# A change to a kernel

A Trainium2 kernel in raw Bass. Each change is traced through the code before it is run; then its result is given, and at the end why.

## The inputs

From the reference program:

~~~python
kernel_name = 'mk_decoder_preln_d2_seqx_r4_7f3829'
~~~

The reference program's inputs, by name, type and shape:

~~~text
x: float32 [2, 1024, 256]
ctx_1024: float32 [2, 77, 256]
mask_1x1xSxS2_ik0: int32 [1, 1, 1024, 77]
L0_attn_Wq: float32 [256, 256]
L0_attn_bq: float32 [256]
L0_attn_Wk: float32 [256, 256]
L0_attn_bk: float32 [256]
L0_attn_Wv: float32 [256, 256]
L0_attn_bv: float32 [256]
L0_attn_Wo: float32 [256, 256]
L0_attn_bo: float32 [256]
L0_xattn_fm_w: float32 [16, 16]
L0_xattn_fm_b: float32 [16]
L0_xattn_fc_w: float32 [256, 512]
L0_xattn_fc_b: float32 [256]
L0_ffn_signatures_raw: float32 [64, 256]
L0_ffn_knot_values: float32 [8]
L0_ffn_temperature: float32 [1]
L0_ffn_compress_w1: float32 [256, 64]
L0_ffn_compress_b1: float32 [64]
L0_ffn_compress_w2: float32 [64, 2]
L0_ffn_compress_b2: float32 [2]
L0_ffn_spline_w1: float32 [64, 2, 16]
L0_ffn_spline_b1: float32 [64, 16]
L0_ffn_spline_w2: float32 [64, 16, 1]
L0_ffn_spline_b2: float32 [64, 1]
L0_ffn_directions: float32 [64, 256]
L0_ffn_norm_gamma: float32 [256]
L0_ffn_norm_beta: float32 [256]
L0_ffn_output_scale: float32 [1]
L1_attn_w_attn: float32 [256, 768]
L1_attn_b_attn: float32 [768]
L1_attn_w_proj: float32 [256, 256]
L1_attn_b_proj: float32 [256]
L1_xattn_wq: float32 [256, 256]
L1_xattn_bq: float32 [256]
L1_xattn_wk: float32 [256, 256]
L1_xattn_bk: float32 [256]
L1_xattn_wv: float32 [256, 256]
L1_xattn_bv: float32 [256]
L1_xattn_wo: float32 [256, 256]
L1_xattn_bo: float32 [256]
L1_ffn_gate_w: float32 [16, 256]
L1_ffn_Wg: float32 [16, 256, 128]
L1_ffn_Wu: float32 [16, 256, 128]
L1_ffn_Wd: float32 [16, 128, 256]
L1_ffn_sg: float32 [256, 128]
L1_ffn_su: float32 [256, 128]
L1_ffn_sd: float32 [128, 256]
~~~

## The kernel

This version passes the check below. Parts that the changes do not touch are left out, as marked.

~~~python
from contextlib import ExitStack
import numpy as np
import concourse.bass as bass
from concourse import mybir
BATCH, SEQ, D = 2, 1024, 256
CTX = 77
HEADS, HD = 16, 16
P = 128
TILES = SEQ // P
DC = D // P
GROUPS = 4
HPG = HEADS // GROUPS
STRIP = 32
HALF_HEADS = P // HD
SPAN = 512
SPANS = SEQ // SPAN
TPS = SPAN // P
PARTS = 3
KSTACK = 6 * HD
EXPERTS, TOPK, INNER = 16, 4, 128
# ... lines 21 to 39 left out
DIVIDE_LAG = 2
TURN_LAG = {"b": 4, "e": 5}
SUMS_LAG = 4
UNIT_TILES = 2
UNIT_STEPS = 3
DISPATCH_START, COMBINE_START, COMBINE_LAG = 13, 12, 2
# ... lines 46 to 58 stand in the diff
AX = mybir.AxisListType
Q_PARTS = (0, 1, 2, 0, 1, 0)
K_PARTS = (0, 0, 0, 1, 1, 2)
CONSTS = {}
_at = 0
for _name, _width in (("ident", P), ("causal01", P), ("headmask", HALF_HEADS), ("sign", 1), ("iota8", 8), ("iota16", EXPERTS),
                      ("tile_ids", ROUTED_UNITS * UNIT_TILES), ("tile_ends", TILES), ("rows_out", TILES * TOPK), ("before", EXPERTS * EXPERTS),
# ... lines 66 to 70 left out
def constants():
    c = np.zeros((P, CONST_COLS), np.float32)
    def put(name, value):
        at, width = CONSTS[name]
# ... lines 75 to 93 left out
        self.sem, self.value = sem, 0
# ... lines 95 to 101 left out
        self.sem, self.value = sem, 0
# ... lines 103 to 107 left out
class Turns:
# ... lines 109 to 113 left out
        for _ in range(n):
# ... lines 115 to 119 left out
    def bank(self, k):
        return self.psum[:, self.places[k][0], :]
    def vacant(self, k):
        i, before, _ = self.places[k]
        return self.emptied[i], before
    def fills(self, k):
        return self.filled[self.places[k][0]], 1
    def full(self, k):
        i, _, before = self.places[k]
        return self.filled[i], before + 1
    def empties(self, k):
        return self.emptied[self.places[k][0]], 1
    def empty(self, k):
        i, before, _ = self.places[k]
        return self.emptied[i], before + 1
def pause(steps):
    for _ in range(steps):
        yield
def drain(stage):
    for _ in stage:
# ... lines 140 to 144 left out
    for n, _ in enumerate(main):
# ... lines 146 to 152 left out
def build(nc, A, out):
    with ExitStack() as ctx:
        def sb(name, shape, dt=F32):
            return ctx.enter_context(nc.sbuf_tensor(name, shape, dt))
        def sem(name):
            return ctx.enter_context(nc.semaphore(name))
        def carve(region, at, n, dt=F32):
            view = region[:, at:at + n]
            return view if dt is F32 else view.bitcast(dt)
# ... lines 162 to 164 left out
        HT = [sb(f"HT{b}", [P, DC, SEQ]) for b in range(BATCH)]
        stack_area = sb("stack_area", [P, 8192])
        area = [sb(f"area{b}", [P, 9728]) for b in range(BATCH)]
        work = [sb(f"work{i}", [P, SPAN]) for i in range(8)]
        W1 = sb("W1", [P, 2048])
# ... lines 170 to 192 left out
        def const(name):
            at, width = CONSTS[name]
# ... lines 195 to 197 left out
        ident = const("ident")
# ... lines 199 to 219 left out
        STACK_ORDER = [("a", b, g) for b in range(BATCH) for g in range(GROUPS)] + [("d", b, g) for b in range(BATCH) for g in range(GROUPS)]
# ... lines 221 to 242 left out
        wgu = [carve(area[c], 3792, EXPERTS * D) for c in range(DC)]
        wgu_shared = [carve(area[c], 7888, D) for c in range(DC)]
# ... lines 245 to 249 left out
        def routing_memory(b):
            m, at = Routing(), [TILES * ROW]
# ... lines 252 to 264 left out
            m.slot_tile = take(TILES * TOPK, I32)
            m.slot_f, m.row_f = take(TILES * TOPK), take(ROUTED_UNITS * UNIT_TILES)
            m.tiles, m.first, m.end = [take(EXPERTS) for _ in range(3)]
            m.expert = take(ROUTED_UNITS * UNIT_TILES)
            m.offset = take(ROUTED_UNITS * UNIT_TILES, I32)
            m.out_row = take(ROUTED_UNITS * UNIT_TILES, I32)
            m.is_k = take(TILES * TOPK * EXPERTS).rearrange("p (t k e) -> p t k e", t=TILES, k=TOPK)
            m.of_k = H[b][:, 4:6, :].rearrange("p a d -> p (a d)").rearrange("p (t k e) -> p t k e", t=TILES, k=TOPK)
            m.wide = H[b][:, 0:3, :].rearrange("p a d -> p (a d)")
            return m
        routing = [routing_memory(b) for b in range(BATCH)]
        rows_dram = [nc.dram_tensor(f"rows_by_slot{b}", (SLOTS, ROW), F32, kind="Internal").ap() for b in range(BATCH)]
# ... lines 277 to 291 stand in the diff
            m, at = Spline(), [0]
            def take(n):
                at[0] += n
                return carve(area[b], at[0] - n, n)
            m.S = take(TILES * GATE_COLS).rearrange("p (t n) -> p t n", t=TILES)
            m.cs, m.ts, m.zc = m.S[:, :, 0:CLUSTERS], m.S[:, :, CLUSTERS:CLUSTERS + TILES_FFN], m.S[:, :, CLUSTERS + TILES_FFN:]
            v8 = [take(TILES * 8).rearrange("p (t n) -> p t n", t=TILES) for _ in range(8)]
# ... lines 299 to 336 left out
        rows_set, maxima_done, weighted_done = sem("rows_set"), sem("maxima_done"), sem("weighted_done")
        values_zeroed = sem("values_zeroed")
        earlier_set, ones_bf_set, chosen_done, slots_done, experts_done = [sem(n) for n in ("earlier_set", "ones_bf_set", "chosen_done", "slots_done", "experts_done")]
        unused_stored = Landing(sem("unused_stored"))
        dispatched = [Landing(sem(f"dispatched{b}")) for b in range(BATCH)]
        unit_landed = [Landing(sem(f"unit{n}_landed")) for n in range(ROW_SLOTS)]
# ... lines 343 to 348 stand in the diff
        def turns(banks, n, signalled=None):
            return Turns(psum, filled, emptied, counts, banks, n, signalled)
        MAIN_T, MAIN_S, SIDE = (0, 1), (2, 3), (6, 7)
        u_ln, u_feat, u_state, u_scores, u_heads, u_out, u_features, u_ctx, u_ctx_turn, u_ctx_sum, u_ctx_out = ({} for _ in range(11))
        u_gates, u_onehot, u_qk, u_v, u_keys, u_route = ({} for _ in range(6))
        for b, t, s, o in ((0, MAIN_T, MAIN_S, (5,)), (1, SIDE, SIDE, (6,))):
            u_ln["a", b], u_feat[b], u_state[b] = turns(t, 4), turns(s, 16), turns(o, 7)
        def plan_heads(b):
            u_scores["a", b] = turns(MAIN_S, 32)
            u_heads["a", b] = [turns((4 + c,), 2 * GROUPS, range(1, 2 * GROUPS, 2)) for c in range(SPANS)]
# ... lines 359 to 411 left out
        UNITS = SHARED_UNITS + ROUTED_UNITS
        FIRST_ROUTED, FIRST_SHARED = (SHARED_UNITS, 0), (0, ROUTED_UNITS)
        def is_routed(b, n):
            return 0 <= n - FIRST_ROUTED[b] < ROUTED_UNITS
        def out_slot(b, routed):
            n = b * ROUTED_UNITS + routed
            return n % OUT_SLOTS, n // OUT_SLOTS
# ... lines 419 to 426 stand in the diff
        LN_AT = {phase: n for n, phase in enumerate("abcdef")}
        SIDE_WORK = (6, 7)
        def in_order(e):
            other = e["linear_inputs"](1)
            advance(e["linear_inputs"](0), other, INPUTS_LEAD)
# ... lines 432 to 463 left out
            for n, _ in enumerate(e["experts"](0)):
                next(other, None)
                next(other, None)
                if FIRST_ROUTED[0] + UNIT_STEPS <= n < DISPATCH_START:
# ... lines 468 to 470 left out
            for n, _ in enumerate(e["experts"](1)):
                next(results, None)
                if n % 2 == 0:
                    next(results, None)
                if n >= COMBINE_START:
                    next(other, None)
# ... lines 477 to 482 stand in the diff
                    t, c = 2 * pair + q // 2, q % 2
                    done = pe.transpose(u.bank(k)[:, q * P:(q + 1) * P], src[:, t, c * P:(c + 1) * P], ident)
                done.then_inc(*u.fills(k))
            def normalise(b, phase):
                u = u_ln[phase, b]
# ... lines 488 to 490 left out
                for pair in range(TILES // 2):
                    pe.wait_ge(ln_h[b], TILES * LN_AT[phase] + 2 * pair + 2)
                    pe.wait_ge(*u.vacant(pair))
                    turn_pair(u, pair, routing[b].rows if phase == "f" else H[b], pair)
                    yield
            def linear_inputs(b):
# ... lines 497 to 499 left out
                for k in range(2 * DC * SPANS):
# ... lines 501 to 503 left out
                    pe.wait_ge(*feat.vacant(2 * k))
# ... lines 505 to 507 left out
                    done.then_inc(*feat.fills(2 * k))
# ... lines 509 to 511 left out
                    pe.wait_ge(*feat.vacant(2 * k + 1))
                    for c in range(DC):
                        done = pe.matmul(feat.bank(2 * k + 1), HT[b][:, c, t * P:(t + 1) * P], w_attn0[:, c, D:3 * D], start=c == 0, stop=c == DC - 1)
                    done.then_inc(*feat.fills(2 * k + 1))
# ... lines 516 to 519 left out
                for c in range(TILES - 1):
                    pe.wait_ge(tok_done[b], c + 1)
                    pe.wait_ge(*state.vacant(c))
# ... lines 523 to 526 left out
                    done.then_inc(*state.fills(c))
                    yield from pause(2)
            def head_turn(b, u, k, o):
                pe.wait_ge(*u.vacant(k))
                for t in range(TPS):
                    done = pe.transpose(u.bank(k)[:, t * P:(t + 1) * P], o[:, t * P:(t + 1) * P], ident)
                done.then_inc(*u.fills(k))
            def linear_heads(b):
                score, heads, state = u_scores["a", b], u_heads["a", b], u_state[b]
                for g in range(GROUPS):
                    slot = slot_of["a", b, g]
                    stack = stacks[slot]
                    for n in range(TILES + HEADS_LAG):
                        if n < TILES:
# ... lines 541 to 543 left out
                            pe.wait_ge(*score.vacant(k))
# ... lines 545 to 547 left out
                            done.then_inc(*score.fills(k))
                        if n >= HEADS_LAG:
# ... lines 550 to 552 left out
                            if q == 0:
                                pe.wait_ge(*heads[c].vacant(2 * g))
# ... lines 555 to 571 left out
            def project(b, u, first, chunks, weight, ready):
                for pair in range(TILES // 2):
                    k = first + pair
                    ready(pair)
                    pe.wait_ge(*u.vacant(k))
# ... lines 577 to 611 left out
            def feature_inputs(b):
# ... lines 613 to 625 left out
                for g in range(GROUPS):
                    done = pe.matmul(u.bank(v)[0:CTX, g * P:(g + 1) * P], ctx_t[:, b, g // 2, :], fmbd[:, g % 2, :], start=g == 0, stop=True,
                                     skip_group_check=True)
                done.then_inc(*u.fills(v))
                pe.wait_ge(*u.vacant(k))
                for g in range(GROUPS):
                    done = pe.matmul(u.bank(k)[:, g * CTX:(g + 1) * CTX], fmbd[:, g % 2, :], ctx_t[:, b, g // 2, :], start=g == 0, stop=True,
                                     skip_group_check=True)
                done.then_inc(*u.fills(k))
                yield from pause(3)
            def context(b, phase):
                masked, at = phase == "e", BATCH * (phase == "e") + b
# ... lines 638 to 652 left out
                for n in range(len(items) + sums_lag):
# ... lines 654 to 671 left out
                    if n >= sums_lag and (n - sums_lag) % TPS == TPS - 1:
                        i = n - sums_lag
                        c, g, _ = items[i]
# ... lines 675 to 741 left out
            def maxima():
                u = u_max
                pe.wait_ge(masks_cast, 3)
                for n in range(len(GROUP_ORDER) + 1):
                    for i, (j, t, half) in enumerate(MAX_BLOCKS):
                        if n < len(GROUP_ORDER):
                            k, slot = max_turn(n, i), slot_of[("d", *GROUP_ORDER[n])]
                            stack, cols = stacks[slot], min(t + 1 - half * TPS, TPS) * P
# ... lines 750 to 754 left out
                            if half == t // TPS:
                                done = pe.matmul(u.bank(k)[:, cols - P:cols], ident_bf[:, :], mask_qk_bf[:, :], start=False, stop=True,
                                                 skip_group_check=True)
# ... lines 758 to 767 left out
            def weighted():
                def values(count):
# ... lines 770 to 773 left out
                    if kb == 0:
                        pe.wait_ge(*heads.vacant(0))
# ... lines 776 to 785 left out
                for count in range(blocks + 4):
# ... lines 787 to 797 left out
                    for j in range(HPG):
                        if count < blocks:
                            k, cols = HPG * block + j, SPAN - off
                            pe.wait_ge(*u.vacant(k))
# ... lines 802 to 805 left out
                            done.then_inc(*u.fills(k))
# ... lines 807 to 817 left out
            def masked_inputs(b):
# ... lines 819 to 821 left out
                for k in range(DC * SPANS):
# ... lines 823 to 825 left out
                    pe.wait_ge(*u.vacant(k))
                    for c in range(DC):
                        done = pe.matmul(u.bank(k), w_x[:, c, m * P:(m + 1) * P], HT[b][:, c, n * SPAN:(n + 1) * SPAN], start=c == 0, stop=c == DC - 1)
                    done.then_inc(*u.fills(k))
                    yield
                for m in range(DC):
                    k = 4 + m
                    pe.wait_ge(*u.vacant(k))
                    for c in range(DC):
                        done = pe.matmul(u.bank(k)[:, 0:CTX], w_x[:, c, D + m * P:D + (m + 1) * P], ctx_t[:, b, c, :], start=c == 0, stop=c == DC - 1)
                    done.then_inc(*u.fills(k))
                pe.wait_ge(*u.vacant(6))
                for c in range(DC):
                    done = pe.matmul(u.bank(6)[0:CTX, 0:D], ctx_t[:, b, c, :], w_x[:, c, 2 * D:3 * D], start=c == 0, stop=c == DC - 1)
                done.then_inc(*u.fills(6))
            def route(b):
# ... lines 842 to 844 left out
                pe.wait_ge(*u.vacant(0))
# ... lines 846 to 851 left out
                done.then_inc(*u.fills(0))
# ... lines 853 to 857 left out
                pe.wait_ge(*u.vacant(1))
                pe.matmul(bank[:, 0:P], earlier_bf, m.chosen.rearrange("p t e -> p (t e)"), start=True, stop=False, skip_group_check=True)
                for t in range(TILES - 1):
                    later = TILES - 1 - t
                    pe.matmul(bank[:, (t + 1) * EXPERTS:P].rearrange("p (n e) -> p n e", e=EXPERTS), ones_bf,
                              m.chosen[:, t, :].unsqueeze(1).to_broadcast([P, later, EXPERTS]), start=False, stop=t == TILES - 2, skip_group_check=True)
                for t in range(TILES):
                    done = pe.matmul(bank[:, P:P + EXPERTS], ones_bf, m.chosen[:, t, :], start=False, stop=t == TILES - 1, skip_group_check=True)
                done.then_inc(*u.fills(1))
# ... lines 867 to 879 stand in the diff
                        pe.wait_ge(unit_landed[slot].sem, 16 * use)
                        pe.wait_ge(*u_x.vacant(routed))
                        for q in range(UNIT_TILES):
                            for c in range(DC):
                                done = pe.transpose(u_x.bank(routed)[:, (q * DC + c) * P:(q * DC + c + 1) * P],
                                                    unit_rows[slot][:, q, c * P:(c + 1) * P], ident)
                        done.then_inc(*u_x.fills(routed))
# ... lines 887 to 920 stand in the diff
            def results(b):
                yield from pause(ROUTED_UNITS)
            def combine(b):
                yield from pause(TILES + COMBINE_LAG)
            in_order(dict(linear_inputs=linear_inputs, linear_heads=linear_heads, attention_out=attention_out, feature_inputs=feature_inputs,
                          context=context, context_out=context_out, spline=spline_layer, attention_inputs=attention_inputs, maxima=maxima,
                          weighted=weighted, masked_inputs=masked_inputs, route=route, experts=experts, results=results, combine=combine,
                          between=lambda where: None))
        def scalar_engine(act):
            def turn_copy(u, k, b, pair):
                act.wait_ge(*u.full(k))
                act.copy(HT[b][:, :, pair * 2 * P:(pair + 1) * 2 * P].rearrange("p c (t n) -> p t c n", t=2),
                         u.bank(k).rearrange("p (t c n) -> p t c n", t=2, c=DC)).then_inc(*u.empties(k))
# ... lines 934 to 938 left out
            def split(b, k, sets, before):
                _, rest, both, _ = sets
                act.copy(both[:, 0, :], before).then_inc(hi_done[b], 1)
                act.wait_ge(rest_done[b], k + 1)
                act.copy(both[:, 1, :], rest).then_inc(mid_done[b], 1)
            def feature(b, k):
                return qfeats[b][:, k // SPANS, k % SPANS * SPAN:(k % SPANS + 1) * SPAN] if k < 4 else linear_sets[b][k % 2][1]
            def split_feature(b, k):
                low, f, both, _ = linear_sets[b][k % 2]
# ... lines 948 to 955 left out
            def linear_inputs(b):
                yield from normalise(b, "a")
                feat = u_feat[b]
                act.wait_ge(*landed["cols"].all())
# ... lines 960 to 974 left out
            def head_copy(u, k, o, summed):
                act.wait_ge(*summed)
                act.copy(o[:, :], u.bank(k)).then_inc(*u.empties(k))
# ... lines 978 to 994 left out
            def feature_inputs(b):
# ... lines 996 to 999 left out
                for k in range(GROUPS * SPANS):
# ... lines 1001 to 1003 left out
                    act.activation(qx[b][:, g, n * SPAN:(n + 1) * SPAN], u.bank(k), ACT.Exp, bias=bias_col[:, 16:17],
                                   scale=const("sign")).then_inc(*u.empties(k))
# ... lines 1006 to 1013 left out
                done.then_inc(*u.empties(k))
                yield
                act.wait_ge(value_signed, b + 1)
                act.activation(vx["b", b][0:CTX, :, :].rearrange("p h e -> p (h e)"), work[0][0:CTX, :], ACT.Exp).then_inc(value_done, 1)
                yield
            def context(b, phase):
                masked, at = phase == "e", BATCH * (phase == "e") + b
# ... lines 1021 to 1028 left out
                for n in range(len(items) + sums_lag):
# ... lines 1030 to 1043 left out
                    if n >= sums_lag and (n - sums_lag) % TPS == TPS - 1:
                        c, g, _ = items[n - sums_lag]
                        group = c * GROUPS + g
                        if not masked or g % 2 == 1:
                            k, slot = (group // 2, g // 2) if masked else (group, g)
                            act.wait_ge(ctx_summed, 8 * at + group + 1)
                            act.copy(ox[b][slot][:, c * SPAN:(c + 1) * SPAN], sums.bank(k)).then_inc(*sums.empties(k))
                    yield
            def spline_layer(b):
                yield from normalise(b, "c")
                u, m = u_gates[b], spline[b]
                for t in range(TILES):
                    act.wait_ge(*u.full(t))
                    act.copy(m.S[:, t, :], u.bank(t)[:, 0:GATE_COLS]).then_inc(*u.empties(t))
# ... lines 1058 to 1073 left out
                for pair in range(TILES // TPS):
                    k = pair * (TPS + 1)
                    act.wait_ge(*u.full(k))
                    act.copy(work[SIDE_WORK[pair]][0:TILES_FFN, :], u.bank(k)[0:TILES_FFN, :]).then_inc(*u.empties(k))
                    yield
                    for q in range(TPS):
# ... lines 1080 to 1082 left out
                        act.copy(m.dirs[:, t, :], u.bank(k + 1 + q)[:, TABLE:TABLE + D]).then_inc(*u.empties(k + 1 + q))
# ... lines 1084 to 1090 left out
            def attention_inputs(b):
                yield from normalise(b, "d")
                u = u_qk[b]
                for k in range(2 * DC * SPANS):
                    yield
                    f, _, both, _ = softmax_sets[b][k % 2]
# ... lines 1097 to 1104 left out
            def weighted():
                blocks = len(GROUP_ORDER) * len(KEY_BLOCKS)
                for count in range(blocks + 4):
                    n, block = count // len(KEY_BLOCKS), count % len(KEY_BLOCKS)
                    for j in range(HPG):
                        if count < blocks:
                            (b, g), (c, kb) = GROUP_ORDER[n], KEY_BLOCKS[block]
                            u, k, cols = u_scores["d", b, g], HPG * block + j, SPAN - max(0, kb * P - c * SPAN)
# ... lines 1113 to 1116 left out
                            act.activation(p[:, 0:cols], u.bank(k)[:, 0:cols], ACT.Exp).then_inc(*u.empties(k))
# ... lines 1118 to 1130 left out
            def route(b):
# ... lines 1132 to 1134 left out
                act.activation(routing[b].sc.rearrange("p t e -> p (t e)"), u.bank(0)[:, 0:P], ACT.Exp, scale=-1.0).then_inc(*u.empties(0))
                yield from pause(ROUTE_STEPS + TILES * TOPK)
            def experts(b):
                u_x, u_g, u_d = u_rows[b], u_gu[b], u_down[b]
                for n in range(UNITS + UNIT_STEPS):
                    x, g, d = n, n - 1, n - 3
                    if is_routed(b, x):
                        routed = x - FIRST_ROUTED[b]
                        act.wait_ge(*u_x.full(routed))
                        if routed >= 2:
                            act.wait_ge(*u_g.full(x - 2))
# ... lines 1146 to 1155 stand in the diff
                        act.wait_ge(*u_d.full(d))
# ... lines 1157 to 1162 stand in the diff
            def combine(b):
                yield from pause(TILES + COMBINE_LAG)
            def between(where):
                if where == "softmax":
                    for c in range(SPANS):
                        act.wait_ge(*u_ctx_sum["b", 1].empty(6 + c))
                    for s in (1, 0, 2):
                        if s == 0:
                            act.wait_ge(x_splined[0], TILES)
                        act.copy(stacks[s]["k"][KSTACK:KSTACK + 2, :, :].rearrange("p j t -> p (j t)"),
                                 const("sign")[KSTACK:KSTACK + 2, :].to_broadcast([2, HPG * SEQ])).then_inc(rows_set, 1)
            act.wait_ge(*landed["consts"].all())
            for o, n in ((ident_bf, "ident"), (mask_qk_bf, "mask_qk"), (mask_kq_bf, "mask_kq")):
                act.copy(o[:, :], const(n)).then_inc(masks_cast, 1)
# ... lines 1177 to 1180 left out
        def vector_engine(dve):
            steps = dve_steps
            def normalise(b, phase):
# ... lines 1184 to 1193 left out
                for pair in range(TILES // 2):
                    dve.wait_ge(ln_scale[b], 2 * s + pair // 2 + 1)
                    for t in (2 * pair, 2 * pair + 1):
                        dve.tensor_scalar(routing[b].rows[:, t, 0:D] if phase == "f" else H[b][:, t, :], X[:, base + t, :], mv[b][:, t, 0:1],
                                          rstd[b][:, 1, t:t + 1], ALU.subtract, ALU.mult).then_inc(ln_h[b], 1)
# ... lines 1199 to 1220 left out
            def linear_inputs(b):
                yield from normalise(b, "a")
                feat, state = u_feat[b], u_state[b]
                weights = chain(mask_weights(), ffn_weights()) if b == 0 else pause(0)
                dve.wait_ge(*landed["cols"].all())
                dve.wait_ge(*landed["row0"].all())
                for k in range(2 * DC * SPANS):
# ... lines 1228 to 1232 left out
                    dve.tensor_scalar(f, feat.bank(2 * k), bias_col[:, 2 * w + m:2 * w + m + 1], 0.0, ALU.add, ALU.max).then_inc(*feat.empties(2 * k))
# ... lines 1234 to 1246 left out
                    dve.tensor_tensor(vaug[b][:, t, :, 0:HD], token[:, D:2 * D].rearrange("p (h e) -> p h e", h=HEADS),
                                      bias_row[:, 1, :].rearrange("p (h e) -> p h e", h=HEADS), ALU.add).then_inc(*feat.empties(2 * k + 1))
# ... lines 1249 to 1253 left out
                drain(weights)
# ... lines 1255 to 1299 left out
            def residual(b, u, k, pair, biased):
                t0 = b * TILES + 2 * pair
# ... lines 1302 to 1333 left out
            def context(b, phase):
                masked, at = phase == "e", BATCH * (phase == "e") + b
# ... lines 1336 to 1551 left out
            def attention_inputs(b):
                yield from normalise(b, "d")
                u = u_qk[b]
                for k in range(2 * DC * SPANS):
                    yield
                    w, m = k // DC % 2, k % DC
                    f, _, both, _ = softmax_sets[b][k % 2]
# ... lines 1559 to 1577 left out
            def maxima():
                u = u_max
                for n in range(len(GROUP_ORDER) + 1):
                    for i, (j, t, half) in enumerate(MAX_BLOCKS):
                        if n < len(GROUP_ORDER):
                            k, cols = max_turn(n, i), min(t + 1 - half * TPS, TPS) * P
# ... lines 1584 to 1610 left out
            def masked_inputs(b):
# ... lines 1612 to 1619 left out
                for m in range(DC):
# ... lines 1621 to 1624 left out
                    done.then_inc(*u.empties(4 + m))
# ... lines 1626 to 1632 left out
                done.then_inc(*u.empties(6))
            def route(b):
# ... lines 1635 to 1653 left out
                dve.tensor_copy(chosen_k, m.index[:, :, 0:TOPK]).then_inc(*steps.up())
# ... lines 1655 to 1665 left out
                dve.tensor_reduce(col, m.best[:, :, 0:TOPK], AX.X, ALU.add).then_inc(*steps.up())
# ... lines 1667 to 1670 left out
                dve.tensor_tensor(m.comb_k.rearrange("p (t k) -> p t k", t=TILES), m.best[:, :, 0:TOPK],
                                  col.unsqueeze(2).to_broadcast([P, TILES, TOPK]), ALU.mult).then_inc(*steps.up())
# ... lines 1673 to 1683 left out
                dve.tensor_tensor(by_expert, before, m.tiles.unsqueeze(1).to_broadcast([P, EXPERTS, EXPERTS]), ALU.mult).then_inc(*steps.up())
                dve.wait_ge(*steps.now())
                dve.tensor_reduce(m.first, by_expert, AX.X, ALU.add).then_inc(*steps.up())
                yield
                dve.wait_ge(*steps.now())
                dve.tensor_tensor(m.end, m.first, m.tiles, ALU.add).then_inc(*steps.up())
                dve.scalar_tensor_tensor(m.slot, m.first.unsqueeze(1).to_broadcast([P, TILES, EXPERTS]), float(P),
                                         u.bank(1)[:, 0:P].rearrange("p (t e) -> p t e", t=TILES), ALU.mult, ALU.add).then_inc(*u.empties(1))
                dve.wait_ge(*u.empty(1))
                dve.tensor_tensor(m.of_k, m.is_k, m.slot.unsqueeze(2).to_broadcast(wide), ALU.mult).then_inc(*steps.up())
# ... lines 1694 to 1702 left out
                dve.scalar_tensor_tensor(m.slot_k, m.slot_k, float(ROUTED_UNITS * UNIT_TILES), m.slot_tile, ALU.mult, ALU.add).then_inc(slots_done, 1)
# ... lines 1704 to 1711 left out
                dve.wait_ge(*steps.now())
                dve.tensor_scalar(m.expert, m.expert, float(EXPERTS - 1), None, ALU.min).then_inc(*steps.up())
                routed_steps[b] = steps.now()
                dve.wait_ge(*steps.now())
                dve.tensor_scalar(m.offset, m.expert, float(D), None, ALU.mult).then_inc(experts_done, 1)
                yield from pause(TILES * TOPK - OFFSETS_LAG)
# ... lines 1718 to 1735 stand in the diff
                        dve.tensor_tensor(X[:, t0:t0 + UNIT_TILES, :], X[:, t0:t0 + UNIT_TILES, :],
                                          u_d.bank(d).rearrange("p (s d) -> p s d", s=UNIT_TILES), ALU.add).then_inc(*u_d.empties(d))
                    if is_routed(b, x):
                        routed = x - FIRST_ROUTED[b]
                        slot, use = routed % ROW_SLOTS, b * (ROUTED_UNITS // ROW_SLOTS) + routed // ROW_SLOTS + 1
                        tiles, mine = slice(UNIT_TILES * routed, UNIT_TILES * (routed + 1)), of_expert[routed % 2]
                        dve.wait_ge(unit_landed[slot].sem, 16 * use)
                        dve.wait_ge(*routed_steps[b])
                        dve.tensor_tensor(mine, unit_rows[slot][:, :, D:D + TOPK], m.expert[:, tiles].unsqueeze(2).to_broadcast([P, UNIT_TILES, TOPK]),
                                          ALU.is_equal).then_inc(*steps.up())
                        dve.wait_ge(*steps.now())
                        dve.tensor_tensor(mine, mine, unit_rows[slot][:, :, D + TOPK:ROW], ALU.mult).then_inc(*steps.up())
                        dve.wait_ge(*steps.now())
# ... lines 1749 to 1754 stand in the diff
            def combine(b):
                slots = RETURN_SLOTS[b]
# ... lines 1757 to 1763 stand in the diff
                                                        routing[b].comb_k[:, t * TOPK + k:t * TOPK + k + 1], X[:, b * TILES + t, :], ALU.mult, ALU.add)
                        if k < TOPK - 1:
                            done.then_inc(*steps.up())
                            dve.wait_ge(*steps.now())
                    done.then_inc(x_final[b], 1)
                    yield
            def between(where):
                if where == "masked":
                    for c in range(SPANS):
                        dve.wait_ge(*u_heads["d"][BATCH - 1, GROUPS - 1, c].empty(1))
                    dve.tensor_tensor(earlier_bf, const("causal01"), ident, ALU.subtract).then_inc(earlier_set, 1)
# ... lines 1775 to 1778 left out
        def gpsimd_engine(pool):
# ... lines 1780 to 1802 left out
            def half_root(b, phase, half):
                pool.wait_ge(ln_stats[b], 2 * LN_AT[phase] + half + 1)
                inverse_root(b, slice(half * TPS, (half + 1) * TPS)).then_inc(ln_scale[b], 1)
# ... lines 1806 to 1812 left out
            def lowest_feature(b, k):
                low, _, both, last = linear_sets[b][k % 2]
# ... lines 1815 to 1840 left out
            def context(b, phase):
                at, count = BATCH * (phase == "e") + b, SPANS * GROUPS * TPS
                for n in range(count + TURN_LAG[phase] + SUMS_LAG):
                    i = n - DIVIDE_LAG
                    if 0 <= i < count and not ((phase, b) == ("e", 1) and i in VECTOR_DIVIDES):
                        of_i = 32 + 8 * (i % 8)
                        ex3 = work[i % 6][:, 0:HPG * CTX].rearrange("p (j k) -> p j k", j=HPG)
                        pool.wait_ge(ctx_inverse, count * at + i + 1)
                        if (phase, b) == ("e", 1) and i == VECTOR_DIVIDES.stop:
                            pool.wait_ge(ctx_prob, count * at + i)
                        pool.tensor_tensor(ex3, ex3, small[:, of_i + 4:of_i + 8].unsqueeze(2).to_broadcast([P, HPG, CTX]),
                                           ALU.mult).then_inc(ctx_prob, 1)
# ... lines 1853 to 1872 left out
            def attention_inputs(b):
                yield from normalise(b, "d", 1, "row2")
                ones_column(b)
                for k in range(2 * DC * SPANS):
                    yield
                    f, _, both, last = softmax_sets[b][k % 2]
# ... lines 1879 to 1893 left out
            def route(b):
# ... lines 1895 to 1899 left out
                for t in range(TILES):
                    for k in range(TOPK):
                        at = t * TOPK + k
# ... lines 1903 to 1907 left out
            def results(b):
                m = routing[b]
                for routed in range(ROUTED_UNITS):
                    slot, _ = out_slot(b, routed)
# ... lines 1912 to 1933 left out
        def sync_engine(sp):
# ... lines 1935 to 1938 left out
            def store_parts(phase, b, name, m, n, count, parts):
                _, _, both, last = parts
# ... lines 1941 to 1946 left out
            def load_stacks(phase, b, g):
                at, slot = STACK_ORDER.index((phase, b, g)), slot_of[phase, b, g]
# ... lines 1949 to 1961 left out
                earlier = [key for key in STACK_ORDER[:at] if slot_of[key] == slot]
# ... lines 1963 to 2028 left out
            def experts(b):
                for n in range(UNITS + UNIT_STEPS):
                    if is_routed(b, n):
                        routed = n - FIRST_ROUTED[b]
# ... lines 2033 to 2045 left out
            def combine(b):
                by_token = outs_dram[b].rearrange("(t p k) d -> t p k d", p=P, k=TOPK)
                slots = RETURN_SLOTS[b]
# ... lines 2049 to 2136 left out
def lay_out(I):
# ... lines 2138 to 2157 left out
    cols = [f["L0_attn_bq"], f["L0_attn_bk"], np.tile(f["L0_xattn_fm_b"], P // HD), np.zeros(3 * P, np.float32),
# ... lines 2159 to 2181 left out
~~~

## The check

Each version is built for the chip and then run in the instruction-level simulator with its race detector on. The run must end, and the outputs must be finite and agree with the reference within bounds. A version can fail by a data race, a semaphore race, a deadlock, NaN or inf, wrong values, a read of memory that it has not written, or a refusal by the build. The simulator fills memory that was never written with NaN and refuses most reads of bytes that still belong to an earlier tile.

## Change 1, to the kernel above

~~~diff
--- before.py
+++ after.py
@@ -46,13 +46,13 @@
 ROUTE_STEPS, POSITIONS_AT, OFFSETS_LAG = 11, 7, 3
 ROUTE_LEAD = 8
 VECTOR_DIVIDES = range(6, 26)
-RETURN_SLOTS = (4, 8)
+RETURN_SLOTS = (4, 6)
 ROUTED_UNITS = 24
 SLOTS = ROUTED_UNITS * UNIT_TILES * P
 SHARED_UNITS = TILES // UNIT_TILES
 ROW = D + 2 * TOPK
 NOBODY, NOWHERE = 1e3, 2.0 ** 20
-ROW_SLOTS, OUT_SLOTS = 3, 11
+ROW_SLOTS, OUT_SLOTS, HIDDEN_SLOTS = 3, 11, 4
 F32, BF16, I32 = mybir.dt.float32, mybir.dt.bfloat16, mybir.dt.int32
 ALU = mybir.AluOpType
 ACT = mybir.ActivationFunctionType
@@ -277,15 +277,14 @@
         outs_dram = [nc.dram_tensor(f"outs_by_token{b}", (SEQ * TOPK, D), F32, kind="Internal").ap() for b in range(BATCH)]
         unit_rows = [W2[:, n * UNIT_TILES * ROW:(n + 1) * UNIT_TILES * ROW].rearrange("p (s n) -> p s n", s=UNIT_TILES) for n in range(ROW_SLOTS)]
         rows_t = [work[n][:, :].rearrange("p (s c n) -> p s c n", s=UNIT_TILES, c=DC) for n in range(2)]
-        hidden = [work[2][:, n * D:(n + 1) * D].rearrange("p (s i) -> p s i", s=UNIT_TILES) for n in range(2)]
-        hidden_t = [work[3][:, n * D:(n + 1) * D].rearrange("p (s n) -> p s n", s=UNIT_TILES) for n in range(2)]
+        hidden_t = [work[2 + n // 2][:, n % 2 * D:(n % 2 + 1) * D].rearrange("p (s n) -> p s n", s=UNIT_TILES) for n in range(HIDDEN_SLOTS)]
         unit_out = [work[4 + n][:, :] for n in range(3)] + [stack_area[:, n * SPAN:(n + 1) * SPAN] for n in range(OUT_SLOTS - 3)]
         of_expert = [work[7][:, n * UNIT_TILES * TOPK:(n + 1) * UNIT_TILES * TOPK].rearrange("p (s k) -> p s k", s=UNIT_TILES) for n in range(2)]
         of_h = [[H[b][:, n * TOPK:(n + 1) * TOPK, :] for n in range(2)] for b in range(BATCH)]
         of_ht = [HT[0][:, c, :].rearrange("p (k d) -> p k d", k=TOPK) for c in range(DC)]
         of_rows = [[carve(area[b], n * TOPK * D, TOPK * D).rearrange("p (k d) -> p k d", k=TOPK) for n in range(2)] for b in range(BATCH)]
-        of_w = [carve(W1, n * TOPK * D, TOPK * D).rearrange("p (k d) -> p k d", k=TOPK) for n in range(2)]
-        returned_rows = [of_h[0] + of_rows[0], of_h[1] + of_rows[1] + of_ht + of_w]
+        unit_w = [W1[:, n * 1024:(n + 1) * 1024].rearrange("p (s c n) -> p s c n", s=UNIT_TILES, c=DC) for n in range(2)]
+        returned_rows = [of_h[0] + of_rows[0], of_h[1] + of_rows[1] + of_ht]
         class Spline:
             pass
         def spline_memory(b):
@@ -343,6 +342,7 @@
         out_landed = [Landing(sem(f"out{n}_landed")) for n in range(OUT_SLOTS)]
         returned_landed = [Landing(sem(f"returned{n}_landed")) for n in range(RETURN_SLOTS[1])]
         out_rows_done, silu_done = sem("out_rows_done"), sem("silu_done")
+        weights_set = [sem(f"weights{c}_set") for c in range(DC)]
         x_final = per_batch("x_final")
         dve_steps, act_steps, pool_steps = Steps(sem("dve_steps")), Steps(sem("act_steps")), Steps(sem("pool_steps"))
         counts = [[0, 0] for _ in range(8)]
@@ -419,8 +419,7 @@
         def results_in(slot, b):
             return len(range(slot, (b + 1) * ROUTED_UNITS, OUT_SLOTS))
         u_rows = [turns((0, 1), ROUTED_UNITS) for _ in range(BATCH)]
-        u_gu = [turns((2, 3), UNITS) for _ in range(BATCH)]
-        u_hidden = [turns((4,), UNITS) for _ in range(BATCH)]
+        u_gu = [turns((2, 3, 4), UNITS) for _ in range(BATCH)]
         u_down = [turns((5, 6), UNITS) for _ in range(BATCH)]
         def stats_steps(phase):
             return FIRST_STATS if phase in "ad" else 0
@@ -477,6 +476,21 @@
             drain(results)
             drain(other)
             drain(e["combine"](1))
+        def copy_weights(engine, copy, b, x, c):
+            routed, m = x - FIRST_ROUTED[b], routing[b]
+            first = UNIT_TILES * routed
+            if routed == 0:
+                engine.wait_ge(experts_done, b + 1)
+                if b == 0:
+                    engine.wait_ge(*u_ctx_out["e", 1].full(TILES // 2 - 1))
+            if routed >= 2:
+                engine.wait_ge(*u_gu[b].full(x - 2))
+            elif b:
+                engine.wait_ge(*u_gu[0].full(FIRST_ROUTED[0] + ROUTED_UNITS - 2 + routed))
+            for q in range(UNIT_TILES):
+                at = engine.value_load(m.offset[0:1, first + q:first + q + 1], min_val=0, max_val=(EXPERTS - 1) * D)
+                done = copy(unit_w[routed % 2][:, q, c, :], wgu[c][:, bass.ds(at, D)])
+            done.then_inc(weights_set[c], 1)
         def tensor_engine(pe):
             def turn_pair(u, k, src, pair):
                 for q in range(4):
@@ -867,13 +881,13 @@
                 yield from pause(ROUTE_STEPS - POSITIONS_AT + TILES * TOPK)
             def experts(b):
                 m = routing[b]
-                u_x, u_g, u_h, u_d = u_rows[b], u_gu[b], u_hidden[b], u_down[b]
+                u_x, u_g, u_d = u_rows[b], u_gu[b], u_down[b]
                 weights_at = {}
                 pe.wait_ge(*landed["moe"].all())
                 for pair in range(TILES // 2):
                     pe.wait_ge(*u_ln["f", b].empty(pair))
                 for n in range(UNITS + UNIT_STEPS):
-                    x, g, h, d = n, n - 1, n - 2, n - 3
+                    x, g, d = n, n - 1, n - 3
                     if is_routed(b, x):
                         routed = x - FIRST_ROUTED[b]
                         slot, use = routed % ROW_SLOTS, b * (ROUTED_UNITS // ROW_SLOTS) + routed // ROW_SLOTS + 1
@@ -887,34 +901,38 @@
                     if 0 <= g < UNITS:
                         if is_routed(b, g):
                             pe.wait_ge(*u_x.empty(g - FIRST_ROUTED[b]))
+                            for c in range(DC):
+                                pe.wait_ge(weights_set[c], b * ROUTED_UNITS + g - FIRST_ROUTED[b] + 1)
                         pe.wait_ge(*u_g.vacant(g))
-                        for q in range(UNIT_TILES):
-                            for c in range(DC):
-                                if is_routed(b, g):
-                                    lhs, w = rows_t[(g - FIRST_ROUTED[b]) % 2][:, q, c, :], wgu[c][:, bass.ds(weights_at[g][q], D)]
-                                else:
-                                    t = UNIT_TILES * (g - FIRST_SHARED[b]) + q
-                                    lhs, w = HT[b][:, c, t * P:(t + 1) * P], wgu_shared[c]
-                                done = pe.matmul(u_g.bank(g)[:, q * D:(q + 1) * D], lhs, w, start=q == 0 and c == 0, stop=c == DC - 1,
-                                                 skip_group_check=True)
+                        first = True
+                        if is_routed(b, g):
+                            for q in range(UNIT_TILES):
+                                for half in range(2):
+                                    cols = slice(half * D + q * P, half * D + (q + 1) * P)
+                                    for c in range(DC):
+                                        done = pe.matmul(u_g.bank(g)[:, cols], unit_w[(g - FIRST_ROUTED[b]) % 2][:, q, c, half * INNER:(half + 1) * INNER],
+                                                         rows_t[(g - FIRST_ROUTED[b]) % 2][:, q, c, :], start=first, stop=c == DC - 1,
+                                                         skip_group_check=True)
+                                        first = False
+                        else:
+                            t0 = UNIT_TILES * (g - FIRST_SHARED[b])
+                            for half in range(2):
+                                for c in range(DC):
+                                    done = pe.matmul(u_g.bank(g)[:, half * D:(half + 1) * D], wgu_shared[c][:, half * INNER:(half + 1) * INNER],
+                                                     HT[b][:, c, t0 * P:(t0 + UNIT_TILES) * P], start=first, stop=c == DC - 1, skip_group_check=True)
+                                    first = False
                         done.then_inc(*u_g.fills(g))
                     if is_routed(b, x):
                         pe.wait_ge(experts_done, b + 1)
                         first = UNIT_TILES * (x - FIRST_ROUTED[b])
                         weights_at[x] = [pe.value_load(m.offset[0:1, first + q:first + q + 1], min_val=0, max_val=(EXPERTS - 1) * D)
                                          for q in range(UNIT_TILES)]
-                    if 0 <= h < UNITS:
-                        pe.wait_ge(*u_g.empty(h))
-                        pe.wait_ge(*u_h.vacant(h))
-                        for q in range(UNIT_TILES):
-                            done = pe.transpose(u_h.bank(h)[:, q * P:(q + 1) * P], hidden[h % 2][:, q, :], ident)
-                        done.then_inc(*u_h.fills(h))
                     if 0 <= d < UNITS:
-                        pe.wait_ge(*u_h.empty(d))
+                        pe.wait_ge(*u_g.empty(d))
                         pe.wait_ge(*u_d.vacant(d))
                         for q in range(UNIT_TILES):
                             w = wd[:, bass.ds(weights_at[d][q], D)] if is_routed(b, d) else wd_shared
-                            done = pe.matmul(u_d.bank(d)[:, q * D:(q + 1) * D], hidden_t[d % 2][:, q, :], w, start=q == 0, stop=True,
+                            done = pe.matmul(u_d.bank(d)[:, q * D:(q + 1) * D], hidden_t[d % HIDDEN_SLOTS][:, q, :], w, start=q == 0, stop=True,
                                              skip_group_check=True)
                         done.then_inc(*u_d.fills(d))
                     yield
@@ -1146,10 +1164,9 @@
                         act.copy(rows_t[routed % 2].rearrange("p s c n -> p (s c n)"), u_x.bank(routed)).then_inc(*u_x.empties(routed))
                     if 0 <= g < UNITS:
                         act.wait_ge(*u_g.full(g))
-                        if g >= 2:
-                            act.wait_ge(*u_hidden[b].full(g - 2))
-                        act.activation(hidden[g % 2], u_g.bank(g).rearrange("p (s n) -> p s n", s=UNIT_TILES)[:, :, 0:INNER],
-                                       ACT.Silu).then_inc(silu_done, 1)
+                        if g >= HIDDEN_SLOTS:
+                            act.wait_ge(*u_d.full(g - HIDDEN_SLOTS))
+                        act.activation(hidden_t[g % HIDDEN_SLOTS].rearrange("p s n -> p (s n)"), u_g.bank(g)[:, 0:D], ACT.Silu).then_inc(silu_done, 1)
                     if is_routed(b, d):
                         routed = d - FIRST_ROUTED[b]
                         slot, use = out_slot(b, routed)
@@ -1157,6 +1174,8 @@
                         if use:
                             act.wait_ge(out_landed[slot].sem, 16 * UNIT_TILES * use)
                         act.copy(unit_out[slot], u_d.bank(d)).then_inc(*u_d.empties(d))
+                    if is_routed(b, x):
+                        copy_weights(act, act.copy, b, x, 0)
                     yield
             def results(b):
                 yield from pause(ROUTED_UNITS)
@@ -1718,18 +1737,13 @@
             routed_steps = {}
             def experts(b):
                 m = routing[b]
-                u_g, u_h, u_d = u_gu[b], u_hidden[b], u_down[b]
+                u_g, u_d = u_gu[b], u_down[b]
                 for n in range(UNITS + UNIT_STEPS):
-                    x, g, h, d = n, n - 1, n - 2, n - 3
+                    x, g, d = n, n - 1, n - 3
                     if 0 <= g < UNITS:
                         dve.wait_ge(silu_done, b * UNITS + g + 1)
-                        dve.tensor_tensor(hidden[g % 2], hidden[g % 2], u_g.bank(g).rearrange("p (s n) -> p s n", s=UNIT_TILES)[:, :, INNER:],
-                                          ALU.mult).then_inc(*u_g.empties(g))
-                    if 0 <= h < UNITS:
-                        dve.wait_ge(*u_h.full(h))
-                        if h >= 2:
-                            dve.wait_ge(*u_d.full(h - 2))
-                        dve.tensor_copy(hidden_t[h % 2].rearrange("p s n -> p (s n)"), u_h.bank(h)[:, 0:D]).then_inc(*u_h.empties(h))
+                        gated = hidden_t[g % HIDDEN_SLOTS].rearrange("p s n -> p (s n)")
+                        dve.tensor_tensor(gated, gated, u_g.bank(g)[:, D:2 * D], ALU.mult).then_inc(*u_g.empties(g))
                     if 0 <= d < UNITS and not is_routed(b, d):
                         t0 = b * TILES + UNIT_TILES * (d - FIRST_SHARED[b])
                         dve.wait_ge(*u_d.full(d))
@@ -1749,6 +1763,7 @@
                         dve.tensor_reduce(m.row_f[:, tiles], mine, AX.X, ALU.add).then_inc(*steps.up())
                         dve.wait_ge(*steps.now())
                         dve.tensor_scalar(m.out_row[:, tiles], m.row_f[:, tiles], NOWHERE, None, ALU.add).then_inc(out_rows_done, 1)
+                        copy_weights(dve, dve.tensor_copy, b, x, 1)
                     yield
             def results(b):
                 yield from pause(ROUTED_UNITS)
@@ -1757,7 +1772,7 @@
                 for t in range(TILES):
                     if t == 0:
                         yield from pause(COMBINE_LAG)
-                    earlier = TILES // RETURN_SLOTS[0] if b and t < RETURN_SLOTS[0] else 0
+                    earlier = TILES // RETURN_SLOTS[0] if b and t % slots < RETURN_SLOTS[0] else 0
                     dve.wait_ge(returned_landed[t % slots].sem, 16 * (earlier + t // slots + 1))
                     for k in range(TOPK):
                         done = dve.scalar_tensor_tensor(X[:, b * TILES + t, :], returned_rows[b][t % slots][:, k, :],
~~~

### Trace

1. Hunks in order.
   - Constants: `RETURN_SLOTS` (4, 8) becomes (4, 6); `HIDDEN_SLOTS = 4` is new.
   - Buffers: `hidden` goes; `hidden_t` becomes four 256-column slots over work[2] and work[3]; `of_w` goes; `unit_w` takes W1 as two 1024-column slots; `returned_rows[1]` loses two entries.
   - Semaphores: two `weights_set` are added, and `returned_landed` shrinks from 8 to 6.
   - Turns: `u_gu` moves to banks (2, 3, 4); `u_hidden` (bank 4) goes.
   - `copy_weights` is new: ScalarE copies c=0 and VectorE c=1.
   - PE: gate/up operands are swapped, the transpose goes, and the down matmul waits on `u_g.empty(d)`.
   - ScalarE: Silu into `hidden_t`, then `copy_weights`.
   - VectorE: in-place product, PSUM evacuation removed, `copy_weights` added.
   - Combine: `earlier` now tests `t % slots`.

2. Sizes. W1 is [P, 2048]; two slots of 1024 = 2 q × 2 c × 256 fill it exactly. `unit_w[..][:, q, c, :]` is 256 wide, as is `wgu[c][:, bass.ds(at, D)]`, and `at` is at most 15·256 = 3840, so the read ends at 4096 = EXPERTS·D. Slots 0 and 1 of `hidden_t` fill work[2], slots 2 and 3 work[3]. `returned_rows[1]` is 2+2+2 = 6, matching `RETURN_SLOTS[1]`. Semaphore count: two added, two removed.

3. Is the swapped product right? For routed g, lhsT is [128 K, 128 inner] and rhs is [128 K, 128 tokens], so the output is inner × tokens at `half * D + q * P`. Gate q=0,1 land in columns 0..255, up in 256..511. For shared units, rhs is 256 tokens wide and lands in the same halves. Silu reads 0:D, VectorE multiplies by D:2D, and both index (q, token). `hidden_t[:, q, :]` is therefore already inner × tokens, the layout the removed transpose used to produce. Values agree with the old silu(first INNER) times the rest.

4. Accumulation. `first` is True only on the first matmul into the bank. The Trainium skill's PSUM page says `first_mm` clears the bits over the whole bank and quadrants, and later groups in disjoint columns then overwrite on their first write and add afterwards. Each (half, q) block gets c=0 as an overwrite and c=1 as an add. The output is 512 fp32, one bank. Stale bits cannot leak in.

5. Banks. `u_gu` has 28 units on banks 2, 3, 4: k=0→2, 1→3, 2→4, 27→2. Batch 1 starts again at bank 2 with counts carried on by `counts`; `vacant` makes PE wait for the previous emptying. The only emptier is VectorE, after `silu_done`, which follows the ScalarE read of that bank. Could PE write a bank while an engine reads it? `pe.wait_ge(*u_g.vacant(g))` closes that. Bank 4 no longer has a second planned user in this phase.

6. Hidden slots. At g=4 ScalarE rewrites slot 0 and waits `u_d.full(0)`; the read by PE at d=0 is at step 3, and ScalarE's g=4 is at step 5, so no cycle. At g=27 it waits `u_d.full(23)`. For batch 1, g=0..3 has no wait: slots 0..3 were last read by batch 0's d=24..27. Those are routed (FIRST_ROUTED[0]=4), and ScalarE's `act.copy(unit_out[slot], u_d.bank(d))` comes behind a wait on each full, which the visible `unit_out` path requires. ScalarE has thus passed d=27. PE reads only after `u_g.empty(d)`, the VectorE product. Closed.

7. First use of work[3] by ScalarE is now at g=2, behind `u_g.full(2)`, a later PE completion than the one that already guarded work[2] at g=0. The earlier users of work[i % 6] are PE-consumed context tiles treated alike for both. The remaining users are in left-out lines.

8. Weight slots. x=4 (routed 0) fills slot 0, x=5 slot 1, x=6 slot 0 again after `u_gu[b].full(4)`, the PE reader of routed 0. Batch 1's routed 0 and 1 wait `u_gu[0].full(26)` and full(27), routed 22 and 23 with slots 0 and 1. PE waits `weights_set[c]` ≥ b·24 + i + 1: 1 first, 24 at the end of batch 0, 25 next, 48 last. One engine increments each semaphore. No overwrite or mixed increment.

9. Do the copies read `wgu` before it lands? Neither ScalarE nor VectorE waits `landed["moe"]` here. PE waits it before all experts; at x=4 ScalarE has already passed `u_g.full(3)`, and VectorE has passed `silu_done` ≥ 4, which follows it. For batch 1 the order carries over. `m.offset` is guarded by `experts_done`, b+1. The chain holds.

10. Cycle? PE step n, g=n-1, needs weights set in step n-1 by ScalarE and VectorE. From PE, ScalarE in step n-1 needs `u_x.full(n-1)`, `u_g.full(n-2)` and `u_d.full(n-4)`, all from PE step n-1 or before; it also waits `out_landed` for the earlier unit that last used its output slot. VectorE needs silu of n-2 and row landings. In step n PE's d=n-3 needs `u_g.empty(n-3)`, produced by VectorE in step n-2. At the last steps the same offsets apply. No cycle inside the loop.

11. W1's old contents. Batch 0, routed 0 waits `u_ctx_out["e", 1].full(3)`, the last pair of context output. If `context_out(1)` came after PE's step 5 in PE order, this would hang: PE would be waiting for weights that wait for it. `in_order` advances `other` twice per experts(0) step, ten times before step 5, but the content of `other` and W1's other readers are left out. Nothing printed places it late.

12. Combine. Batch 0 gives semaphores 0..3 two landings each. Batch 1: t=0..3 wait 48, t=4,5 wait 16, t=6,7 on slots 0,1 have `6 % 6 = 0 < 4`, earlier 2, wait 16·(2+1+1)=64. That counts correctly, where the old test would have given 32. Slot reuse on the sync engine goes by its own `slots = RETURN_SLOTS[b]`; batch 0 already reuses with 4 slots and 8 tiles, the waiting lines being left out. `W1` is no longer a DMA target in the combine, so late weights and returned rows do not meet.

13. Operand legality. `gated` is SBUF in and out with one PSUM input, within the VectorE rule. Copies are fp32 SBUF to SBUF. Two-engine value loads follow the form PE uses already.

14. Weighing: values, banks, hidden slots and weight counts close. The riskiest new access is the first write into W1, closed by `engine.wait_ge(*u_ctx_out["e", 1].full(TILES // 2 - 1))` as far as the lines show; its placement in the order is the residual risk of a hang or a race. The forecast is a pass.

Verdict before the run: it passes the check (chance of passing: 77 in 100).

### Result

The version passed the check.

## Why change 1 passed

A near version failed with a data race:

~~~text
RaceCondition: Single-core race (core 0)
READ(H1) without proper synchronization with prior op WRITE(H1) that updates returned0_landed to 64, but this READ only waited on returned0_landed >= 48. The prior op is SDMA packets on HWDGE queue of SP (qSPDynamicHW) engines 0,1,2,3,4,5,6,7,8,9,10,11,12,13,14,15 (#377 on engine 0).
Prior Instruction I-680 :  SP DMACopy wait:S[x_final1]>=1 out=[dt.float32@H1_set:[[2048, 128], [1, 1024]]] in=[dt.float32@outs_by_token1_set+786432:[[1024, 128], [1, 1024]]] queue=qSPDynamicHW mode=Copy oob_is_err=True cce_op=AluOpType.bypass single_packet=False ant_dge_precooked=True  update:S[returned0_landed]+=16
[cut]
~~~

From that version to this one:

~~~diff
--- before.py
+++ after.py
@@ -1773,5 +1773,5 @@
                     if t == 0:
                         yield from pause(COMBINE_LAG)
-                    earlier = TILES // RETURN_SLOTS[0] if b and t < RETURN_SLOTS[0] else 0
+                    earlier = TILES // RETURN_SLOTS[0] if b and t % slots < RETURN_SLOTS[0] else 0
                     dve.wait_ge(returned_landed[t % slots].sem, 16 * (earlier + t // slots + 1))
                     for k in range(TOPK):
~~~

The easiest place to break is the combine count once `RETURN_SLOTS` goes from (4, 8) to (4, 6). `returned_landed[s]` is shared by both batches. Batch 0 spreads 8 tiles over 4 slots, so semaphores 0 to 3 each take two landings, or 32. Batch 1's waits must add those two on every use of slots 0 to 3.

With 8 slots, each batch 1 tile had its own slot, so `t < RETURN_SLOTS[0]` and `t % slots < RETURN_SLOTS[0]` picked the same tiles. With 6 slots, tiles 6 and 7 return to slots 0 and 1. The line `earlier = TILES // RETURN_SLOTS[0] if b and t % slots < RETURN_SLOTS[0] else 0` gives them 16·(2+1+1) = 64.

The near version kept `t < RETURN_SLOTS[0]`. Tile 6 then waited for 16·(0+1+1) = 32, already covered by tile 0's wait for 48. The message reports this: the read of H1 "only waited on returned0_landed >= 48", while the prior write brings it to 64. That DMA's source offset, 786432 = 6·128·1024, is tile 6.

The rule comes from the code's counts and the message. The DMA page agrees that only the full increment means the data has landed.

The trace in hindsight. The forecast was right. 

Step 12 decided it: it derived 64 for tiles 6 and 7 and 32 under the old test, which is the near version's fault. Step 14 nevertheless ranked the first write into W1 as the riskiest access.

Step 11's order of `other`, step 7's earlier users of the work tiles, and step 12's remark that W1 "is no longer a DMA target" rested partly on left-out lines. The pass shows that the W1 order neither deadlocked nor raced in the simulator; it says nothing about the chip.

To carry over. When a change shrinks a ring of slots whose landing semaphores are shared by two batches, recount every wait on a reused slot, and check whether a test on the tile index must become a test on the slot index.
